# A change to a kernel

A Trainium2 kernel in raw Bass. Each change is traced through the code before it is run; then its result is given, and at the end why.

## The inputs

From the reference program:

~~~python
kernel_name = 'mk_seq_preln_d2_jaxref_r4_5c98be'
~~~

The reference program's inputs, by name, type and shape:

~~~text
L0_attn_x: float32 [8, 1024, 256]
L0_attn_Wq: float32 [256, 256]
L0_attn_Wk: float32 [256, 256]
L0_attn_Wv: float32 [256, 256]
L0_ffn_w_gate: float32 [704, 256]
L0_ffn_w_up: float32 [704, 256]
L0_ffn_w_down: float32 [256, 704]
L1_attn_Wq: float32 [256, 256]
L1_attn_bq: float32 [256]
L1_attn_Wk: float32 [256, 256]
L1_attn_bk: float32 [256]
L1_attn_Wv: float32 [256, 256]
L1_attn_bv: float32 [256]
L1_attn_Wo: float32 [256, 256]
L1_attn_bo: float32 [256]
L1_attn_proj: float32 [64, 16]
L1_attn_W1: float32 [1024, 256]
L1_attn_b1: float32 [1024]
L1_attn_W2: float32 [256, 1024]
L1_attn_b2: float32 [256]
L1_attn_g2: float32 [256]
L1_attn_be2: float32 [256]
L1_attn_g3: float32 [256]
L1_attn_be3: float32 [256]
L1_ffn_ln_gamma: float32 [256]
L1_ffn_ln_beta: float32 [256]
L1_ffn_fc1_q: int32 [256, 1024]
L1_ffn_fc1_scales: float32 [2, 1024]
L1_ffn_fc1_bias: float32 [1024]
L1_ffn_fc2_q: int32 [1024, 256]
L1_ffn_fc2_scales: float32 [8, 256]
L1_ffn_fc2_bias: float32 [256]
~~~

## The kernel

This version passes the check below. Parts that the changes do not touch are left out, as marked.

~~~python
from contextlib import ExitStack
import numpy as np
import concourse.bass as bass
from concourse import mybir
F32 = mybir.dt.float32
F32R = mybir.dt.float32r
I32 = mybir.dt.int32
ALU = mybir.AluOpType
ACT = mybir.ActivationFunctionType
AX = mybir.AxisListType
P = 128
B, S, D = 8, 1024, 256
KD = D // P
TB = S // P
T = B * TB
EPS = 1e-5
BANK = 512
MASKED = -1e30
BLK = 16
FF = 704
# ... lines 21 to 27 left out
class Tally:
    def __init__(self, eng, sem, per=0):
        self.eng, self.sem, self.per, self.base, self.n = eng, sem, per, 0, 0
    def turn(self, i):
# ... lines 32 to 35 left out
    def wait(self):
        self.eng.wait_ge(self.sem, self.base + self.n)
    def close(self):
        assert self.n == self.per, (self.n, self.per)
class Core:
    def __init__(self, nc, ctx):
# ... lines 42 to 44 left out
        self.ident = self.sbuf("ident", [P, P])
# ... lines 46 to 56 left out
        sem = self.sem_scope.enter_context(self.nc.semaphore(name))
# ... lines 58 to 60 left out
        before = self.sem_scope, self.sems
# ... lines 62 to 64 left out
        for sem in self.finished[1]:
# ... lines 66 to 68 left out
class Moments:
    STEPS = 6
    def __init__(self, core, name, n):
# ... lines 72 to 76 left out
        self.steps = n + self.STEPS
# ... lines 78 to 93 left out
class Fp4:
# ... lines 95 to 104 left out
    def scales(self, dve, step, v, slot):
        step.add(dve.tensor_reduce(self.amax[:, :], self.blocked(v), AX.X, ALU.max, apply_absolute_value=True))
# ... lines 107 to 122 left out
class Fp4Weights:
    PIECES = B
# ... lines 125 to 147 left out
    def vector(self, dve, tally, b, stage):
        if stage == 0:
            tally.turn(b)
# ... lines 151 to 154 left out
            dve.sem_inc(self.scaled, 1)
# ... lines 156 to 162 left out
    def divide(self, pool, b):
        pool.wait_ge(self.scaled, b + 1)
        pool.sem_inc(self.core.waited, 1)
        self.fp4.divide(pool, self.piece(b), 0).then_inc(self.divided, 1)
    def restore(self, pool, b):
        pool.wait_ge(self.rounded, b + 1)
        pool.sem_inc(self.core.waited, 1)
        self.fp4.restore(pool, self.piece(b), 0).then_inc(self.quantised, 1)
def split(dve, parts, value, step):
    hi, lo = parts
    step.add(dve.tensor_copy(hi, value))
    step.wait()
    step.add(dve.tensor_tensor(lo, value, hi.bitcast(F32), ALU.subtract))
# ... lines 176 to 179 left out
def part(pair, *index):
    return tuple(a[index] for a in pair)
def tiles_of(dram):
    return dram.rearrange("b s d -> (b s) d").rearrange("(t p) d -> p t d", p=P)
def make_constants(core, pool, made):
    ident = core.ident
    pool.memset(core.minus_half[:, :], -0.5).then_inc(made, 1)
    pool.memset(ident[:, :], 0.0).then_inc(made, 1)
    pool.wait_ge(made, 2)
    pool.affine_select(out=ident[:, :], in_=ident[:, :], compare_op=ALU.not_equal, fill=1.0,
# ... lines 190 to 194 left out
def attention_layer(core, dram, fp4_weights):
    nc = core.nc
    with ExitStack() as ctx:
        outer, core.ctx = core.ctx, ctx
        sbuf, psum, sem = core.sbuf, core.psum, core.sem
        x, ident = core.x, core.ident
        def pair(name, shape):
            return tuple(sbuf(f"a_{name}_{e}", shape, F32R) for e in ("hi", "lo"))
# ... lines 203 to 206 left out
        mask_r, ident_r = sbuf("a_mask_r", [P, P], F32R), sbuf("a_ident_r", [P, P], F32R)
# ... lines 208 to 215 left out
        probs = sbuf("a_probs", [P, 2, S])
        probsT = [pair(f"probsT{s}", [P, S]) for s in range(2)]
        neg_max = sbuf("a_neg_max", [P, TB])
        row_sum = sbuf("a_row_sum", [P, TB])
        inv_sum = sbuf("a_inv_sum", [P, TB])
        ps_score = psum("a_ps_score", [P, 4 * BANK])
        ps_turn = [psum(f"a_ps_turn{s}", [P, BANK]) for s in range(2)]
        ps_out = [psum(f"a_ps_out{s}", [P, BANK]) for s in range(2)]
        core.ctx = outer
        weights_loaded, weights_split = sem("a_weights_loaded"), sem("a_weights_split")
        x0_loaded, x_loaded = sem("a_x0_loaded"), sem("a_x_loaded")
        made, masked = sem("a_constants_made"), sem("a_mask_made")
        ln_step, next_step = sem("a_ln_step"), sem("a_next_step")
        next_var_ready, next_rstd_ready = sem("a_next_var_ready"), sem("a_next_rstd_ready")
        var_ready = sem("a_var_ready")
        rstd_ready = sem("a_rstd_ready")
        xn_ready = sem("a_xn_ready")
        turned = sem("a_turned")
        turned_hi = sem("a_turned_hi")
        turned_lo = sem("a_turned_lo")
        w_score_done, w_score_hi, w_score_lo = sem("a_w_score_done"), sem("a_w_score_hi"), sem("a_w_score_lo")
        proj_done = sem("a_proj_done")
        proj_hi, proj_lo = sem("a_proj_hi"), sem("a_proj_lo")
        score_done = sem("a_score_done")
        max_ready = sem("a_max_ready")
        probs_ready = sem("a_probs_ready")
        out_done = sem("a_out_done")
# ... lines 243 to 272 stand in the diff
                        for e in pieces:
                            front(b + 1, e[0], int(e[1:]))
                def beside(m):
                    if m == 0:
                        tile(b, "fp4", 0)
                    if 1 <= m < 5:
                        tile(b, "moments", m - 1)
                    if m == 4:
                        tile(b, "fp4", 1)
                    if m == 5:
# ... lines 283 to 304 stand in the diff
            def loop(eng):
                for m in range(7):
# ... lines 307 to 312 stand in the diff
                    body(b, False)
                body(B - 1, True)
            return loop
        block = ctx.enter_context(nc.Block())
        @block.sync
        def _(sync):
            load_x(core, sync, dram["x"], range(1), x0_loaded)
            for k, n in enumerate(("a_wq", "a_wk", "a_wvT")):
                sync.dma_start(raw[:, k], dram[n].rearrange("(c p) o -> p c o", p=P)).then_inc(weights_loaded, 16)
            load_x(core, sync, dram["x"], range(1, B), x_loaded)
            fp4_weights.load(sync, dram["f_gate"], dram["f_up"], dram["f_down"])
        @block.gpsimd
        def _(pool):
            make_constants(core, pool, made)
            pool.memset(mask[:, :], 0.0).then_inc(masked, 1)
            pool.wait_ge(masked, 1)
            pool.affine_select(out=mask[:, :], in_=mask[:, :], compare_op=ALU.is_ge, fill=MASKED,
                               base=0, pattern=[[-1, P]], channel_multiplier=1).then_inc(masked, 1)
            fp4_weights.clear(pool)
            def root(b):
                pool.wait_ge(var_ready, b + 1)
                pool.tensor_tensor(rstd[:, :], var_eps[:, :], core.minus_half[:, :], ALU.pow).then_inc(rstd_ready, 1)
                pool.wait_ge(rstd_ready, 2 * b + 1)
                pool.tensor_tensor(shift[:, :], moments.mean[:, :], rstd[:, :], ALU.mult).then_inc(rstd_ready, 1)
            def beside(b):
# ... lines 338 to 340 left out
                pool.sem_inc(core.waited, 1)
# ... lines 342 to 344 left out
                pool.sem_inc(core.waited, 1)
# ... lines 346 to 349 left out
            with pool.Fori(0, B - 1) as b:
                root(b + 1)
                beside(b)
            beside(B - 1)
        @block.vector
        def _(dve):
# ... lines 356 to 358 left out
            def take_moments(b, m):
                if m == 0:
                    step.turn(b)
                    if isinstance(b, int):
                        dve.wait_ge(x0_loaded, 16)
                    else:
                        dve.wait_ge(x_loaded, 16 * (B - 1))
                if m < 2:
                    for j in range(m * TB // 2, (m + 1) * TB // 2):
                        step.add(dve.bn_stats(moments.stats[:, j, :], x[:, bass.ds(b * TB + j, 1), :]))
                else:
                    step.wait()
                    moments.combine(dve, step, var_eps[:, :], EPS, sign=-1).then_inc(var_ready, 1)
                    step.close()
                    if isinstance(b, int):
                        split_weights()
            def split_weights():
                dve.wait_ge(weights_loaded, 48)
                for k, n in enumerate("qkv"):
                    split(dve, part(w[n], slice(None)), raw[:, k], split_tally)
                dve.wait_ge(made, 3)
                split_tally.add(dve.tensor_copy(ident_r[:, :], ident[:, :]))
                dve.wait_ge(masked, 2)
                split_tally.add(dve.tensor_copy(mask_r[:, :], mask[:, :]))
            def tile(b, what, i):
# ... lines 384 to 391 stand in the diff
                        hi, lo = part(probsT[s], slice(None), cols)
                        dve.wait_ge(turned_hi, use + 1)
                        dve.tensor_tensor(lo, ps_turn[probs_use(0, i, k) % 2][:, 0:cols.stop - cols.start],
                                          hi.bitcast(F32), ALU.subtract).then_inc(turned_lo, 1)
                elif what == "fp4":
                    fp4_weights.vector(dve, fp4_tally, b, i)
                elif what == "moments":
                    if i == 0:
                        next_tally.turn(b)
                        dve.wait_ge(x_updated, (b + 1) * TB + 2)
                        dve.sem_inc(core.waited, 1)
                    if i < 4:
                        for j in (2 * i, 2 * i + 1):
                            next_tally.add(dve.bn_stats(next_moments.stats[:, j, :], x[:, bass.ds(b * TB + j, 1), :]))
                    else:
                        next_tally.wait()
                        next_moments.combine(dve, next_tally, next_var_eps[:, :], EPS,
                                             mean=core.mean[:, bass.ds(b * TB, TB)], sign=-1).then_inc(next_var_ready, 1)
                        next_tally.close()
                elif what == "weigh":
                    dve.wait_ge(probs_ready, b * TB + i + 1)
                    dve.reciprocal(inv_sum[:, i:i + 1], row_sum[:, i:i + 1]).then_inc(inv_ready, 1)
                    dve.wait_ge(inv_ready, b * TB + i + 1)
                    dve.wait_ge(out_done, b * TB + i + 1)
                    xt = x[:, b * TB + i, :]
                    dve.scalar_tensor_tensor(xt, ps_out[s][:, 0:D], inv_sum[:, i:i + 1], xt,
                                             ALU.mult, ALU.add).then_inc(x_updated, 1)
            def front(b, what, m):
                if what == "n":
                    if m < 3:
                        take_moments(b, m)
                elif what == "w":
                    for c in range(KD):
                        dve.wait_ge(w_score_hi, c + 1)
                        dve.scalar_tensor_tensor(w_score[1][:, c, :], ps_score[:, c * BANK:c * BANK + D], D ** -0.5,
                                                 w_score[0][:, c, :].bitcast(F32), ALU.mult, ALU.subtract).then_inc(w_score_lo, 1)
                elif what == "t":
                    c, cols = xn_fill(m)
                    dve.wait_ge(turned_hi, xn_use(b, m) + 1)
                    dve.tensor_tensor(xnT[1][:, c, cols], ps_turn[m % 2][:, :], xnT[0][:, c, cols].bitcast(F32),
# ... lines 432 to 449 stand in the diff
                        cols = probs_cols(i, k)
                        act.wait_ge(turned, probs_use(b, i, k) + 1)
                        act.activation(probsT[s][0][:, cols], ps_turn[probs_use(0, i, k) % 2][:, 0:cols.stop - cols.start],
                                       ACT.Copy).then_inc(turned_hi, 1)
                elif what == "fp4" and i == 1:
                    fp4_weights.scalar(act, b)
            def front(b, what, m):
                if what == "n" and m >= 3:
                    act.wait_ge(rstd_ready, 2 * b + 2)
                    for j in range((m - 3) * TB // 4, (m - 2) * TB // 4):
                        act.activation(xn[:, j, :], x[:, b * TB + j, :], ACT.Identity, scale=rstd[:, j:j + 1],
                                       bias=shift[:, j:j + 1]).then_inc(xn_ready, 1)
                elif what == "w":
                    for c in range(KD):
                        act.wait_ge(w_score_done, c + 1)
                        act.activation(w_score[0][:, c, :], ps_score[:, c * BANK:c * BANK + D], ACT.Copy,
                                       scale=D ** -0.5).then_inc(w_score_hi, 1)
                elif what == "t":
                    c, cols = xn_fill(m)
                    act.wait_ge(turned, xn_use(b, m) + 1)
# ... lines 470 to 497 stand in the diff
                    for k in range(banks[i]):
# ... lines 499 to 505 stand in the diff
                    pe.wait_ge(x_updated, b * TB + i + 1)
                    for j in range(i + 1):
                        mm = product(pe, ps_out[s][:, 0:D], part(probsT[s], slice(None), slice(j * P, (j + 1) * P)),
                                     part(v, slice(None), j), start=(j == 0), stop=(j == i))
                    mm.then_inc(out_done, 1)
            def front(b, what, m):
                first = isinstance(b, int)
                if what == "w":
                    pe.wait_ge(weights_split, 8)
                    for c in range(KD):
                        for k in range(KD):
                            mm = product(pe, ps_score[:, c * BANK:c * BANK + D],
                                         part(w["q"], slice(None), k, slice(c * P, (c + 1) * P)),
                                         part(w["k"], slice(None), k), start=(k == 0), stop=(k == KD - 1))
                        mm.then_inc(w_score_done, 1)
                elif what == "t":
                    c, cols = xn_fill(m)
                    pe.wait_ge(xn_ready, b * TB + 4 * (m // 2) + 4)
                    wait_count(pe, turned_lo, xn_use(b, m) - 1)
                    for j in range(4):
                        mm = pe.transpose(ps_turn[m % 2][:, j * P:(j + 1) * P],
                                          xn[:, 4 * (m // 2) + j, c * P:(c + 1) * P], ident[:, :])
                    mm.then_inc(turned, 1)
# ... lines 529 to 555 stand in the diff
        eng.wait_ge(sem, value)
def pipeline(eng, turns, phases, unroll=2, between={}):
    depth = max(lag for lag, _ in phases)
    first = -(-(depth + 2) // unroll) * unroll
    end = turns - (turns - first) % unroll
    def alone(s):
        for lag, run in phases:
            if 0 <= s - lag < turns:
                run(s - lag, (s - lag) % unroll)
    for s in range(first):
        alone(s)
        if s in between:
            between[s]()
    with eng.Fori(0, (end - first) // unroll) as i:
        for k in range(unroll):
            for lag, run in phases:
                run(i * unroll + (first + k - lag), (k - lag) % unroll)
    for s in range(end, turns + depth):
        alone(s)
def fp4_layer(core, dram, weights, performer_raw):
    nc = core.nc
    with ExitStack() as ctx:
        outer, core.ctx = core.ctx, ctx
        sbuf, psum, sem = core.sbuf, core.psum, core.sem
        x, ident = core.x, core.ident
        def pair(name, shape):
            return tuple(sbuf(f"f_{name}_{e}", shape, F32R) for e in ("hi", "lo"))
        gate_w, up_w = pair("gate_w", [P, KD, FF]), pair("up_w", [P, KD, FF])
        down_w = pair("down_w", [P, KF, D])
        with ExitStack() as prep:
            core.ctx = prep
            ps_w = [core.psum(f"f_ps_w{s}", [P, BANK]) for s in range(4)]
# ... lines 588 to 591 left out
            for raw_w, w in ((weights.gate, gate_w), (weights.up, up_w)):
                for c in range(KD):
                    for r0, r1 in ((0, full), (full, KF)):
                        moves = [(raw_w[0:min(P, FF - r * P), r, c * P:(c + 1) * P], (r - r0) * P) for r in range(r0, r1)]
                        c0, c1 = r0 * P, min(FF, r1 * P)
                        fills.append((moves, P, c1 - c0, part(w, slice(None), c, slice(c0, c1))))
            for r in range(KF - 1):
                moves = [(weights.down[:, c, r * P:(r + 1) * P], c * P) for c in range(D // P)]
                fills.append((moves, P, D, part(down_w, slice(None), r)))
            moves = [(weights.down[:, c, FF - P:FF], c * P) for c in range(D // P)]
            fills.append((moves, P, D, part(down_w, slice(None), KF - 1)))
# ... lines 603 to 607 left out
            def _(dve):
                for n, (moves, rows, cols, w) in enumerate(fills):
                    dve.wait_ge(w_hi, n + 1)
                    dve.tensor_tensor(w[1], ps_w[n % 4][0:rows, 0:cols], w[0].bitcast(F32), ALU.subtract).then_inc(w_lo, 1)
# ... lines 612 to 616 left out
            def _(pe):
                pe.wait_ge(weights.quantised, weights.PIECES + 1)
                for n, (moves, rows, cols, w) in enumerate(fills):
                    wait_count(pe, w_lo, n - 3)
                    for src, at in moves:
                        mm = pe.transpose(ps_w[n % 4][0:rows, at:at + src.shape[0]], src,
                                          ident[0:src.shape[0], 0:src.shape[0]])
                    mm.then_inc(w_turned, 1)
            @block.scalar
            def _(act):
                for n, (moves, rows, cols, w) in enumerate(fills):
                    act.wait_ge(w_turned, n + 1)
                    act.activation(w[0], ps_w[n % 4][0:rows, 0:cols], ACT.Copy).then_inc(w_hi, 1)
# ... lines 630 to 640 left out
        ps_gate = psum("f_ps_gate", [P, 2, BANK])
        ps_up = psum("f_ps_up", [P, 2, BANK])
        ps_n = psum("f_ps_n", [P, G * KD * P])
        ps_h = psum("f_ps_h", [P, 2 * BANK])
# ... lines 645 to 679 left out
        def _(dve):
            n_tally, h_tally = Tally(dve, n_step, 4), Tally(dve, h_step, 4)
            n_round, h_round = Tally(dve, n_round_step, 1), Tally(dve, h_round_step, 1)
            def scales_n(t, s):
                n_tally.turn(t)
# ... lines 685 to 688 left out
                dve.sem_inc(n_scaled, 1)
            def round_n(t, s):
                n_round.turn(t)
# ... lines 692 to 702 left out
            def scales_h(t, s):
                h_tally.turn(t)
# ... lines 705 to 708 left out
                dve.sem_inc(h_scaled, 1)
            def round_h(t, s):
                h_round.turn(t)
# ... lines 712 to 770 left out
        def _(pe):
            def turn_n(t, s):
                pe.wait_ge(n_quantised, t + 1)
                wait_count(pe, n_lo, t)
                for j in range(G):
                    for c in range(KD):
                        k = j * KD + c
                        mm = pe.transpose(ps_n[:, k * P:(k + 1) * P],
                                          n_q[s][:, j * D + c * P:j * D + (c + 1) * P], ident[:, :])
                mm.then_inc(n_turned, 1)
            def widen(j, which):
                w, ps, done, read = ((gate_w, ps_gate, gate_done, silu_ready), (up_w, ps_up, up_done, h_ready))[which]
                def phase(t, s):
                    pe.wait_ge(n_lo, t + 1)
                    wait_count(pe, read, G * t + j)
                    for a in range(2):
                        for c in range(KD):
                            k = j * KD + c
                            mm = product(pe, ps[:, a, 0:FH], part(n_T[s], slice(None), slice(k * P, (k + 1) * P)),
                                         part(w, slice(None), c, slice(a * FH, (a + 1) * FH)),
# ... lines 791 to 793 left out
            def turn_h(j):
                def phase(t, s):
                    pe.wait_ge(h_quantised, t + 1)
                    wait_count(pe, h_lo, 2 * (G * t + j))
                    for c in range(KF):
                        at = j * FF + min(c * P, FF - P)
                        mm = pe.transpose(ps_h[:, c * P:(c + 1) * P], h_q[s][:, at:at + P], ident[:, :])
                    mm.then_inc(h_turned, 1)
                return phase
            def narrow(j):
                def phase(t, s):
# ... lines 805 to 808 left out
                    for c in range(KF - 1):
                        product(pe, out, part(h_T[j], slice(None), slice(c * P, (c + 1) * P)), part(down_w, slice(None), c),
# ... lines 811 to 847 left out
def performer_attention(core, dram, attn_dram, raw, mlp_raw):
    nc = core.nc
    outer = core.ctx
    with ExitStack() as ctx:
        core.ctx = ctx
        sbuf, psum = core.sbuf, core.psum
        x, ident, mean, rstd = core.x, core.ident, core.mean, core.rstd
        def pair(name, shape):
            return tuple(sbuf(f"{name}_{e}", shape, F32R) for e in ("hi", "lo"))
# ... lines 857 to 864 left out
        with ExitStack() as prep:
# ... lines 866 to 885 left out
            def _(dve):
# ... lines 887 to 890 left out
                split(dve, part(proj, slice(None)), raw.proj[:, :], step)
# ... lines 892 to 907 left out
        squares = sbuf("p_squares", [P, 2, KD, BANK])
# ... lines 909 to 925 left out
        ps_turn = psum("p_ps_turn", [P, 2 * BANK])
        ps_feat = [psum(f"p_ps_feat{s}", [P, 2 * BANK]) for s in range(2)]
        ps_a = psum("p_ps_a", [P, BANK])
        ps_b = psum("p_ps_b", [P, BANK])
        core.ctx = outer
        sem = core.sem
# ... lines 932 to 937 left out
        proj_done = sem("p_proj_done")
# ... lines 939 to 955 left out
        def _(sync):
            mlp_raw.load_w1(sync, dram)
            for s in range(2):
                sync.sem_inc(attn_stored[s], 1)
            with sync.Fori(0, B) as b:
# ... lines 961 to 964 left out
            for s in range(2):
                sync.wait_ge(attn_stored[s], 16 * B * TB // 4 + 1)
        @block.gpsimd
        def _(pool):
            def tile_of_v(i):
                return v[:, i].rearrange("p h w -> p (h w)")
            with pool.Fori(0, B) as b:
# ... lines 972 to 987 left out
        FRONT = ["t0 t1", "t2 t3 k0", "k1 k2", "k3 v0", "v1 s0 v2", "v3 s1 f0", "f1 f2", "f3 f4", "f5 f6 f7"]
        def front_pieces(slot):
            return [(e[0], int(e[1:])) for e in FRONT[slot].split()]
        def bank_of(fill):
            half, c = fill // 2, fill % 2
            return (ps_feat[half][:, c * BANK:(c + 1) * BANK], slice(half * BANK, (half + 1) * BANK), c)
        def run(tail, merged):
            def loop(eng):
                merged(None, 0)
                with eng.Fori(0, B - 1) as b:
                    tail(b, False)
                    merged(b, b + 1)
                tail(B - 1, True)
                merged(B - 1, None)
            return loop
        @block.vector
        def _(dve):
# ... lines 1005 to 1008 left out
            def statistics(b, tiles):
                if tiles[0] == 0:
                    ln.turn(b)
# ... lines 1012 to 1024 left out
            def split_proj(b, k, fill):
                bank, cols, c = bank_of(fill)
                dve.wait_ge(kq_hi, b * 8 + 4 * k + fill + 1)
                dve.scalar_tensor_tensor(kqT[1][:, c, cols], bank, bias["kq"[k]][:, c:c + 1],
                                         kqT[0][:, c, cols].bitcast(F32), ALU.add, ALU.subtract).then_inc(kq_lo, 1)
            def front(b, what, m):
                if what == "t":
                    half, c = m // 2, m % 2
                    cols = slice(half * BANK, (half + 1) * BANK)
                    dve.wait_ge(nT_hi, b * 4 + m + 1)
                    dve.tensor_tensor(nT[1][:, c, cols], ps_turn[:, c * BANK:(c + 1) * BANK],
                                      nT[0][:, c, cols].bitcast(F32), ALU.subtract).then_inc(nT_lo, 1)
                elif what == "k":
                    split_proj(b, 0, m)
                elif what == "v":
                    dve.wait_ge(proj_done, b * 12 + 4 + m + 1)
# ... lines 1041 to 1048 left out
                elif what == "f":
                    dve.wait_ge(kf_copied, b * TB + m + 1)
                    small_k.add(dve.tensor_reduce(kmax[:, m, :], kf[:, m, :].rearrange("p (h m) -> p h m", h=HEADS),
                                                  AX.X, ALU.max))
# ... lines 1053 to 1063 left out
            def merged(b_out, b_front):
                if b_out is not None:
                    small_o.turn(b_out)
                if b_front is not None:
                    small_k.turn(b_front)
                for i in range(SLOTS):
# ... lines 1070 to 1075 left out
                    if b_front is not None:
                        for what, m in front_pieces(i):
                            front(b_front, what, m)
# ... lines 1079 to 1082 left out
            def tail(b, last):
                small_k.turn(b)
                small_k.n = TB
                small_k.wait()
                small_t.turn(b)
                dve.tensor_reduce(kmax_all[:, :], kmax[:, :, :].rearrange("p t h -> p h t"),
                                  AX.X, ALU.max).then_inc(kmax_ready, 1)
                split_proj(b, 1, 0)
                dve.wait_ge(kmax_turned, b + 1)
                small_t.add(dve.tensor_reduce(stab_col[:, :], ps_b[0:HEADS, 0:P], AX.X, ALU.max))
                small_t.wait()
                dve.tensor_scalar(stab_diag[:, :], ident[0:HEADS, 0:HEADS], stab_col[:, :], None,
# ... lines 1095 to 1106 left out
                for i in range(TB):
# ... lines 1108 to 1110 left out
                    small_t.add(dve.tensor_reduce(q_shift[:, s, :], f, AX.X, ALU.max))
# ... lines 1112 to 1127 left out
                for r in range(2):
                    rows = slice(r * M, (r + 1) * M)
# ... lines 1130 to 1140 left out
        def _(act):
            act.sem_inc(attn_copied, 1)
            def project(b, k, fill):
                bank, cols, c = bank_of(fill)
                act.wait_ge(proj_done, b * 12 + 8 * k + fill + 1)
                act.activation(kqT[0][:, c, cols], bank, ACT.Identity, bias=bias["kq"[k]][:, c:c + 1])
                act.activation(squares[:, fill // 2, c, :], bank, ACT.Square,
                               bias=bias["kq"[k]][:, c:c + 1]).then_inc(kq_hi, 1)
            def front(b, what, m):
                if what == "t":
                    half, c = m // 2, m % 2
                    act.wait_ge(n_turned, b * 4 + m + 1)
                    act.activation(nT[0][:, c, half * BANK:(half + 1) * BANK], ps_turn[:, c * BANK:(c + 1) * BANK],
# ... lines 1154 to 1159 left out
            def merged(b_out, b_front):
                for i in range(SLOTS):
# ... lines 1162 to 1168 left out
                    for what, m in pieces[:1]:
                        front(b_front, what, m)
# ... lines 1171 to 1175 left out
                    for what, m in pieces[1:]:
                        front(b_front, what, m)
# ... lines 1178 to 1192 left out
        def _(pe):
            def project(name, fill):
                bank, cols, c = bank_of(fill)
                for k in range(KD):
                    mm = product(pe, bank, part(w[name], slice(None), k, slice(c * P, (c + 1) * P)),
                                 part(nT, slice(None), k, cols), start=(k == 0), stop=(k == KD - 1))
                mm.then_inc(proj_done, 1)
            def half_squares(b, ps, k, half):
                pe.wait_ge(kq_hi, b * 8 + 4 * k + 2 * half + 2)
                for j in range(4):
                    t = 4 * half + j
                    for c in range(KD):
                        mm = pe.matmul(ps[:, t * HEADS:(t + 1) * HEADS], squares[:, half, c, j * P:(j + 1) * P],
                                       square_sum[:, c, :], start=(c == 0), stop=(c == KD - 1))
                mm.then_inc(halfsq_done, 1)
            def features(i):
                for c in range(KD):
                    mm = product(pe, ps_feat[i % 2][:, c * BANK:(c + 1) * BANK],
                                 part(kqT, slice(None), c, slice(i * P, (i + 1) * P)), part(proj, slice(None)))
                return mm
            def front(b, what, m, b_out, slot):
                if what == "t":
                    half, c = m // 2, m % 2
                    pe.wait_ge(n_ready, b * TB + 4 * half + 4)
# ... lines 1217 to 1220 left out
                    for j in range(4):
                        mm = pe.transpose(ps_turn[:, c * BANK + j * P:c * BANK + (j + 1) * P],
                                          n[:, 4 * half + j, c * P:(c + 1) * P], ident[:, :])
# ... lines 1224 to 1227 left out
                elif what == "v":
                    pe.wait_ge(kq_lo, b * 8 + m + 1)
                    bank = bank_of(m)[0]
                    for u in range(2):
                        t = 2 * m + u
                        for k in range(KD):
                            mm = product(pe, bank[:, u * D:(u + 1) * D], part(nT, slice(None), k, slice(t * P, (t + 1) * P)),
                                         part(w["v"], slice(None), k), start=(k == 0), stop=(k == KD - 1))
                    mm.then_inc(proj_done, 1)
# ... lines 1237 to 1246 left out
            def merged(b_out, b_front):
                if b_out is not None:
                    pe.wait_ge(ctx_copied, 2 * b_out + 2)
                for i in range(SLOTS):
                    pieces = front_pieces(i) if b_front is not None else []
                    j = i - 1
                    if b_out is not None and j >= 0:
                        pe.wait_ge(mixed_ready, b_out * TB + j + 1)
                        pe.wait_ge(attn_copied, b_out * TB + j + 1)
                        for c in range(KD):
                            mm = pe.transpose(ps_b[:, c * P:(c + 1) * P], mixed[j % 2][:, c * P:(c + 1) * P], ident[:, :])
# ... lines 1258 to 1266 left out
                    for what, m in pieces[:1]:
                        front(b_front, what, m, b_out, i)
                    if b_out is not None and j >= 0:
                        pe.wait_ge(mixedT_lo, b_out * TB + j + 1)
                        for c in range(KD):
                            mm = product(pe, ps_b[:, 0:D], part(mixedT[j % 2], slice(None), slice(c * P, (c + 1) * P)),
                                         part(wo, slice(None), c), start=(c == 0), stop=(c == KD - 1))
                        mm.then_inc(attn_done, 1)
                    for what, m in pieces[1:]:
                        front(b_front, what, m, b_out, i)
            def tail(b, last):
# ... lines 1278 to 1282 left out
                pe.transpose(ps_b[0:HEADS, 0:P], kmax_all[:, :], ident[:, :]).then_inc(kmax_turned, 1)
# ... lines 1284 to 1289 left out
                for half in range(2):
                    half_squares(b, ps_a, 1, half)
                for i in range(TB + 2):
# ... lines 1293 to 1298 left out
                    if i >= 2:
# ... lines 1300 to 1302 left out
                        for k in range(PAIRS):
                            mm = pe.transpose(ps_turn[:, k * P:(k + 1) * P], qf[i % 2][:, k * P:(k + 1) * P], ident[:, :])
# ... lines 1305 to 1325 left out
GM = 4
# ... lines 1327 to 1329 left out
class Mlp:
    N, WIDE, Z = 1, 2, 3
    def __init__(self, core, name, func):
        def pair(n, shape):
            return tuple(core.sbuf(f"{name}_{n}_{e}", shape, F32R) for e in ("hi", "lo"))
        self.core, self.name, self.func, self.pair = core, name, func, pair
        self.w1, self.w2 = pair("w1", [P, KD, FM]), pair("w2", [P, FC, D])
        self.b1 = core.sbuf(f"{name}_b1", [P, FC])
        self.scale, self.shift = core.sbuf(f"{name}_scale", [P, KD]), core.sbuf(f"{name}_shift", [P, KD])
    def allocate(self, outer):
        core, name = self.core, self.name
        self.n = [core.sbuf(f"{name}_n{s}", [P, GM, D]) for s in range(2)]
        self.h = core.sbuf(f"{name}_h", [P, KD, BANK])
        self.h2 = [self.pair(f"h{s}", [P, KD, BANK]) for s in range(2)]
        self.a = [core.sbuf(f"{name}_a{s}", [P, BANK]) for s in range(RING)]
        self.a2 = self.pair("a", [P, FC, BANK])
        self.ps_n = core.psum(f"{name}_ps_n", [P, KD * BANK])
        self.ps_wide = [core.psum(f"{name}_ps_wide{s}", [P, BANK]) for s in range(2)]
# ... lines 1348 to 1360 left out
    def wait_z(self, eng, t):
        eng.wait_ge(self.z_added, FC * (t + 1))
    def tensor(self, pe):
        ident = self.core.ident
        def turn_n(t, s):
            pe.wait_ge(self.n_ready, t + 1)
            for c in range(KD):
                wait_count(pe, self.h_ready, KD * (t - 1) + c + 1)
                for j in range(GM):
                    mm = pe.transpose(self.ps_n[:, c * BANK + j * P:c * BANK + (j + 1) * P],
                                      self.n[s][:, j, c * P:(c + 1) * P], ident[:, :])
                mm.then_inc(self.n_turned, 1)
        def widen(f):
            def phase(t, s):
                if f == 0:
                    if isinstance(t, int) and t == 0:
# ... lines 1377 to 1379 left out
                for c in range(KD):
                    mm = product(pe, self.ps_wide[f % 2][:, :], part(self.w1, slice(None), c, slice(f * P, (f + 1) * P)),
                                 part(self.h2[s], slice(None), c), start=(c == 0), stop=(c == KD - 1))
                mm.then_inc(self.wide_done, 1)
            return phase
        def narrow(f):
            def phase(t, s):
                if f == 0:
                    if isinstance(t, int) and t == 0:
# ... lines 1389 to 1391 left out
                for j in range(GM):
                    hi, lo = part(self.a2, slice(None), f, slice(j * P, (j + 1) * P))
                    z = self.ps_z[s][:, j * D:(j + 1) * D]
                    for k, (a, w) in enumerate(((hi, self.w2[0]), (hi, self.w2[1]), (lo, self.w2[0]))):
# ... lines 1396 to 1407 left out
    def scalar(self, act, w1, w2, vectors_ready):
# ... lines 1409 to 1411 left out
        def scale_n(t, s):
            for c in range(KD):
                act.wait_ge(self.n_turned, KD * t + c + 1)
                wait_count(act, self.h_lo, KD * (t - 1) + c + 1)
                act.activation(self.h[:, c, :], self.ps_n[:, c * BANK:(c + 1) * BANK], ACT.Identity,
# ... lines 1417 to 1429 left out
        high_weights(0, w1, self.w1)
        pipeline(act, NM, phases, between={0: vectors_ready, 1: lambda: high_weights(1, w2, self.w2)})
    def low_weights(self, dve, k, w):
        hi, lo = (self.w1, self.w2)[k]
        dve.wait_ge(self.w_hi, k + 1)
        dve.tensor_tensor(lo[:, :, :], w, hi[:, :, :].bitcast(F32), ALU.subtract).then_inc(self.w_lo, 1)
    def split_h(self, dve, first=False):
        def phase(t, s):
            if isinstance(t, int) and t == 0 and not first:
                return
            for c in range(KD):
                hi, lo = part(self.h2[s], slice(None), c)
# ... lines 1442 to 1454 left out
class MlpRaw:
    def __init__(self, raw):
        self.w1 = raw[:, 0:KD * FM].rearrange("p (c o) -> p c o", c=KD)
        self.w2 = raw[:, KD * FM:KD * FM + FC * D].rearrange("p (c o) -> p c o", c=FC)
# ... lines 1459 to 1461 left out
    def load_w1(self, sync, dram):
        sync.dma_start(self.w1[:, :, :], dram["m_w1T"].rearrange("(c p) o -> p c o", p=P)).then_inc(self.w1_loaded, 16)
    def load_q(self, sync, dram):
        for to, of in ((self.w1[:, :, :].bitcast(I32), dram["d_q1"].rearrange("(c p) o -> p c o", p=P)),
                       (self.w2[:, :, :].bitcast(I32), dram["d_q2"].rearrange("(c p) o -> p c o", p=P))):
            sync.dma_start(to, of).then_inc(self.q_loaded, 16)
def performer_mlp(core, dram, attn_dram, raw):
    nc, outer = core.nc, core.ctx
    with ExitStack() as ctx:
# ... lines 1471 to 1485 left out
        sem = core.sem
# ... lines 1487 to 1497 left out
        def _(sync):
            def load_weights():
# ... lines 1500 to 1505 left out
                sync.dma_start(raw.w2[:, :, :], dram["m_w2T"].rearrange("(c p) o -> p c o", p=P)).then_inc(w2_loaded, 16)
# ... lines 1507 to 1538 left out
        def _(dve):
            Y_MADE = GM + 1 + y_moments.steps
            y_tally, o_tally = Tally(dve, y_step, Y_MADE + GM), Tally(dve, o_step, 1 + o_moments.steps + GM)
            def make_y(t, s):
                y_tally.turn(t)
# ... lines 1544 to 1555 left out
            def normalise_y(t, s):
                y_tally.turn(t)
# ... lines 1558 to 1565 left out
                dve.sem_inc(mlp.n_ready, 1)
            def take_z(t, s):
                o_tally.turn(t)
# ... lines 1569 to 1573 left out
                dve.sem_inc(mlp.z_read, 1)
                o_moments.take(dve, o_tally, [o[:, j, :] for j in range(GM)])
                o_moments.combine(dve, o_tally, o_var[:, :], EPS).then_inc(o_var_ready, 1)
            def update_x(t, s):
                o_tally.turn(t)
# ... lines 1579 to 1589 left out
            def split_first_h():
                dve.wait_ge(w2_loaded, 16)
                dve.sem_inc(mlp.w_ready, 1)
# ... lines 1593 to 1595 left out
            def split_w2(t, s):
                if isinstance(t, int) and t == 1:
                    mlp.low_weights(dve, 1, raw.w2[:, :, :])
            dve.wait_ge(raw.w1_loaded, 16)
            dve.sem_inc(mlp.w_ready, 1)
            mlp.low_weights(dve, 0, raw.w1[:, :, :])
# ... lines 1602 to 1608 left out
        def _(act):
            mlp.scalar(act, raw.w1[:, :, :], raw.w2[:, :, :], lambda: act.wait_ge(vectors_loaded, 16 * 8))
# ... lines 1611 to 1614 left out
def dequantised_mlp(core, dram, out_dram, raw):
    nc, outer = core.nc, core.ctx
    with ExitStack() as ctx:
# ... lines 1618 to 1629 left out
        sem = core.sem
# ... lines 1631 to 1661 left out
        def _(dve):
            VARIANCE = moments.steps + 1
            STEPS = VARIANCE + 1 + GM + 2
            tally = Tally(dve, step_done, STEPS)
            def statistics(t, s):
                tally.turn(t)
# ... lines 1668 to 1673 left out
            def normalise(t, s):
                tally.turn(t)
                tally.n = VARIANCE + 1
                if isinstance(t, int) and t == 0:
                    dve.wait_ge(scale1_loaded, 16)
                    dequantise(raw.w1, scale1)
                if isinstance(t, int) and t == 1:
                    dve.wait_ge(scale2_loaded, 16)
                    dequantise(raw.w2, scale2)
# ... lines 1683 to 1688 left out
                dve.sem_inc(mlp.n_ready, 1)
# ... lines 1690 to 1696 left out
            def take_z(t, s):
# ... lines 1698 to 1703 left out
                dve.sem_inc(out_ready, 1)
# ... lines 1705 to 1712 left out
            def split_w2(t, s):
                if isinstance(t, int) and t == 1:
# ... lines 1715 to 1751 left out
def program(nc, d):
    with ExitStack() as ctx:
# ... lines 1754 to 1756 left out
        attn = nc.dram_tensor("attn", [B, S, D], F32).ap()
# ... lines 1758 to 1764 left out
def kernel(**inputs):
# ... lines 1766 to 1772 left out
    dram["out"] = nc.dram_tensor("out", (B, S, D), F32, kind="ExternalOutput").ap()
# ... lines 1774 to 1776 left out
~~~

## The check

Each version is built for the chip and then run in the instruction-level simulator with its race detector on. The run must end, and the outputs must be finite and agree with the reference within bounds. A version can fail by a data race, a semaphore race, a deadlock, NaN or inf, wrong values, a read of memory that it has not written, or a refusal by the build. The simulator fills memory that was never written with NaN and refuses most reads of bytes that still belong to an earlier tile.

## Change 1, to the kernel above

~~~diff
--- before.py
+++ after.py
@@ -243,30 +243,44 @@
         inv_ready = sem("a_inv_ready")
         x_updated = sem("a_x_updated")
         banks = [(i + 1 + 3) // 4 for i in range(TB)]
-        FILLS = 8
         USES = sum(banks) + 4
+        LAST = banks[TB - 1]
+        FILLS = [("q", 0), ("q", 1), ("v", 0), ("v", 1), ("q", 2), ("q", 3), ("v", 2), ("v", 3)]
         def probs_use(b, i, k):
-            return 4 + b * USES + sum(banks[:i]) + k
+            if i < TB - 1:
+                return b * USES + 4 + LAST + sum(banks[:i]) + k
+            ends = isinstance(b, int) and b == B - 1
+            return (b + 1) * USES + (0 if ends else 2) + k
         def xn_use(b, m):
-            return b * USES + m
+            return b * USES + (m if m < 2 else m + LAST)
+        def first_bank(i):
+            return i if banks[i] == 1 else 2 * (i % 2)
+        def probs_at(i):
+            return slice(BANK * (i // 2 % 2) if banks[i] == 1 else 0, None)
         def xn_fill(m):
             return m % 2, slice((m // 2) * BANK, (m // 2 + 1) * BANK)
         def proj_fill(m):
             bank = ps_score[:, (m % 4) * BANK:(m % 4 + 1) * BANK]
-            if m < 4:
-                c, half = m % 2, m // 2
+            what, n = FILLS[m]
+            if what == "q":
+                c, half = n % 2, n // 2
                 return bank, part(qT, slice(None), c, slice(half * BANK, (half + 1) * BANK))
-            return bank, tuple(e[:, 2 * (m - 4):2 * (m - 4) + 2, :].rearrange("p t d -> p (t d)") for e in v)
+            return bank, tuple(e[:, 2 * n:2 * n + 2, :].rearrange("p t d -> p (t d)") for e in v)
         def probs_cols(i, k):
             return slice(k * BANK, min((i + 1) * P, (k + 1) * BANK))
-        MOMENTS = ["", "", "", "n0", "n1", "n2", "n3 n4", "n5 n6"]
-        def schedule(tile, front):
+        AHEAD = ["", "", "n0", "n1", "n2", "n3 n4", "n5 n6", ""]
+        TILES = ["", "", "s2 t0", "s3 w0 t1", "s4 w1 t2", "s5 w2 t3 w3 t4", "s6 w4 t5", "s7 t6 w5"]
+        STEPS = {"s": "scores", "t": "turn", "w": "weigh"}
+        def skip_uses(eng, sem):
+            eng.wait_ge(sem, 2)
+            eng.sem_inc(sem, LAST)
+        def schedule(tile, front, skip_turn):
             def projections(b, beside):
-                for m in range(FILLS):
+                for m in range(len(FILLS)):
                     front(b, "p", m)
-                    if m == 6:
-                        tile(b, "scores", 0)
                     beside(m)
+                tile(b, "scores", 0)
+                tile(b, "scores", 1)
             def body(b, last):
                 def ahead(*pieces):
                     if not last:
@@ -283,22 +297,17 @@
                         tile(b, "moments", 4)
                     if m == 7:
                         tile(b, "fp4", 2)
-                for i in range(1, TB):
-                    tile(b, "scores", i)
-                    if i == TB - 1:
-                        tile(b, "turn", i - 1)
-                    if i >= 2:
-                        tile(b, "weigh", i - 2)
-                    if i < TB - 1:
-                        tile(b, "turn", i - 1)
-                    ahead(*MOMENTS[i].split())
+                for i in range(2, TB):
+                    for e in TILES[i].split():
+                        tile(b, STEPS[e[0]], int(e[1:]))
+                    ahead(*AHEAD[i].split())
+                ahead("t0", "t1")
                 tile(b, "turn", TB - 1)
                 tile(b, "weigh", TB - 2)
-                ahead("t0", "t1")
+                ahead("t2", "t3")
                 tile(b, "weigh", TB - 1)
-                ahead("t2", "t3")
                 if last:
-                    for m in range(FILLS):
+                    for m in range(len(FILLS)):
                         beside(m)
                 else:
                     projections(b + 1, beside)
@@ -307,6 +316,8 @@
                     front(0, "n", m)
                 front(0, "w", 0)
                 for m in range(4):
+                    if m == 2:
+                        skip_turn(eng)
                     front(0, "t", m)
                 projections(0, lambda m: None)
                 with eng.Fori(0, B - 1) as b:
@@ -384,8 +395,8 @@
                 s = i % 2
                 if what == "scores":
                     dve.wait_ge(score_done, b * TB + i + 1)
-                    dve.tensor_reduce(neg_max[:, i:i + 1], ps_score[:, 2 * s * BANK:2 * s * BANK + (i + 1) * P],
-                                      AX.X, ALU.max, negate=True).then_inc(max_ready, 1)
+                    at = first_bank(i) * BANK
+                    dve.tensor_reduce(neg_max[:, i:i + 1], ps_score[:, at:at + (i + 1) * P], AX.X, ALU.max, negate=True).then_inc(max_ready, 1)
                 elif what == "turn":
                     for k in range(banks[i]):
                         use, cols = probs_use(b, i, k), probs_cols(i, k)
@@ -432,18 +443,21 @@
                                       ALU.subtract).then_inc(turned_lo, 1)
                 else:
                     bank, (hi, lo) = proj_fill(m)
-                    dve.wait_ge(proj_hi, b * FILLS + m + 1)
+                    dve.wait_ge(proj_hi, b * len(FILLS) + m + 1)
                     dve.tensor_tensor(lo, bank, hi.bitcast(F32), ALU.subtract).then_inc(proj_lo, 1)
             dve.sem_inc(x_updated, 2)
             dve.sem_inc(fp4_weights.quantised, 1)
-            schedule(tile, front)(dve)
+            schedule(tile, front, lambda eng: skip_uses(eng, turned_lo))(dve)
         @block.scalar
         def _(act):
             def tile(b, what, i):
                 s = i % 2
                 if what == "scores":
                     act.wait_ge(max_ready, b * TB + i + 1)
-                    act.activation(probs[:, s, 0:(i + 1) * P], ps_score[:, 2 * s * BANK:2 * s * BANK + (i + 1) * P],
+                    if i in (4, 5):
+                        act.wait_ge(turned, probs_use(b, i - 2, 0) + 1)
+                    at = first_bank(i) * BANK
+                    act.activation(probs[:, s, probs_at(i)][:, 0:(i + 1) * P], ps_score[:, at:at + (i + 1) * P],
                                    ACT.Exp, bias=neg_max[:, i:i + 1], accum_out=row_sum[:, i:i + 1]).then_inc(probs_ready, 1)
                 elif what == "turn":
                     for k in range(banks[i]):
@@ -470,28 +484,28 @@
                     act.activation(xnT[0][:, c, cols], ps_turn[m % 2][:, :], ACT.Copy).then_inc(turned_hi, 1)
                 elif what == "p":
                     bank, (hi, lo) = proj_fill(m)
-                    act.wait_ge(proj_done, b * FILLS + m + 1)
+                    act.wait_ge(proj_done, b * len(FILLS) + m + 1)
                     act.activation(hi, bank, ACT.Copy).then_inc(proj_hi, 1)
-            schedule(tile, front)(act)
+            schedule(tile, front, lambda eng: skip_uses(eng, turned_hi))(act)
         @block.tensor
         def _(pe):
             def tile(b, what, i):
                 s = i % 2
                 if what == "scores":
-                    if i >= 2:
-                        pe.wait_ge(probs_ready, b * TB + i - 1)
+                    at = first_bank(i) * BANK
+                    if i < 4:
+                        pe.wait_ge(proj_lo, b * len(FILLS) + 5 + i)
                     else:
-                        pe.wait_ge(proj_lo, b * FILLS + 6 + 2 * i)
+                        pe.wait_ge(probs_ready, b * TB + (2 if i == 4 else i - 1))
                     for k in range(banks[i]):
                         cols = probs_cols(i, k)
-                        out = ps_score[:, 2 * s * BANK + cols.start:2 * s * BANK + cols.stop]
+                        out = ps_score[:, at + cols.start:at + cols.stop]
                         last_bank = k == banks[i] - 1
                         for c in range(KD):
                             mm = product(pe, out, part(qT, slice(None), c, slice(i * P, (i + 1) * P)),
                                          part(xnT, slice(None), c, cols), start=(c == 0), stop=(c == KD - 1 and not last_bank))
                         if last_bank:
-                            at = 2 * s * BANK + i * P
-                            mm = pe.matmul(ps_score[:, at:at + P], ident_r[:, :], mask_r[:, :], start=False, stop=True)
+                            mm = pe.matmul(ps_score[:, at + i * P:at + (i + 1) * P], ident_r[:, :], mask_r[:, :], start=False, stop=True)
                     mm.then_inc(score_done, 1)
                 elif what == "turn":
                     pe.wait_ge(probs_ready, b * TB + i + 1)
@@ -499,7 +513,7 @@
                         pe.wait_ge(turned_lo, probs_use(b, i, k) - 1)
                         for j in range(4 * k, min(i + 1, 4 * k + 4)):
                             mm = pe.transpose(ps_turn[probs_use(0, i, k) % 2][:, (j % 4) * P:(j % 4 + 1) * P],
-                                              probs[:, s, j * P:(j + 1) * P], ident[:, :])
+                                              probs[:, s, probs_at(i)][:, j * P:(j + 1) * P], ident[:, :])
                         mm.then_inc(turned, 1)
                 elif what == "weigh":
                     pe.wait_ge(turned_lo, probs_use(b, i, banks[i] - 1) + 1)
@@ -529,27 +543,28 @@
                 elif what == "p":
                     if first and m == 0:
                         pe.wait_ge(w_score_lo, KD)
-                    if m in (0, 2):
-                        pe.wait_ge(turned_lo, xn_use(b, m + 1) + 1)
+                    if m in (0, 4):
+                        pe.wait_ge(turned_lo, xn_use(b, 1 + m // 2) + 1)
                     if m >= 4:
-                        pe.wait_ge(proj_lo, b * FILLS + m - 3)
+                        pe.wait_ge(proj_lo, b * len(FILLS) + m - 3)
                     elif not first:
                         pe.wait_ge(probs_ready, b * TB - 1 + m // 2)
                     bank = proj_fill(m)[0]
-                    if m < 4:
-                        c, half = m % 2, m // 2
+                    what, n = FILLS[m]
+                    if what == "q":
+                        c, half = n % 2, n // 2
                         for k in range(KD):
                             mm = product(pe, bank, part(w_score, slice(None), k, slice(c * P, (c + 1) * P)),
                                          part(xnT, slice(None), k, slice(half * BANK, (half + 1) * BANK)),
                                          start=(k == 0), stop=(k == KD - 1))
                     else:
                         for u in range(2):
-                            t = 2 * (m - 4) + u
+                            t = 2 * n + u
                             for k in range(KD):
                                 mm = product(pe, bank[:, u * D:(u + 1) * D], part(xnT, slice(None), k, slice(t * P, (t + 1) * P)),
                                              part(w["v"], slice(None), k), start=(k == 0), stop=(k == KD - 1))
                     mm.then_inc(proj_done, 1)
-            schedule(tile, front)(pe)
+            schedule(tile, front, lambda eng: skip_uses(eng, turned))(pe)
         core.ctx = outer
 def wait_count(eng, sem, value):
     if not (isinstance(value, int) and value <= 0):
~~~

### Trace

1. The hunks, in order.
- Constants: `FILLS` becomes a list of q and v fills. `probs_use`, `xn_use` renumber the `ps_turn` uses (`turned`, `turned_hi`, `turned_lo`). `first_bank` places scores in `ps_score`, and `probs_at` places them in `probs`. `skip_uses` is new, and `schedule` gets a third argument.
- Body: `TILES` and `AHEAD` reorder scores, turn, weigh and the norm pieces. `t0 t1` go before turn 7 and `t2 t3` before weigh 7. Scores 0 and 1 move after all projections.
- Start: `skip_turn(eng)` runs before `t2` of turn 0.
- DVE: the max reads at `first_bank(i)`; `proj_hi` waits use `len(FILLS)`.
- ACT: the exp reads and writes at the new places, with an added wait on `turned` for tiles 4 and 5.
- PE scores: new banks and new waits on `proj_lo` and `probs_ready`.
- PE turn: reads the new `probs` place.
- PE projections: new order, with `turned_lo` waits at m 0 and 4.

2. Use numbers. `banks` is 1,1,1,1,2,2,2,2, so the sum is 12, `USES` 16 and `LAST` 2. For b=0 the order is t0=0, t1=1, skip 2 and 3, t2=4, t3=5. Turns 0 to 3 are 6 to 9, turn 4 is 10,11, turn 5 is 12,13, turn 6 is 14,15. Next come t0=16, t1=17, turn 7 of b=0 = 16+2+k = 18,19, t2=20, t3=21, and turn 0 of b=1 = 22. The issue order has no gap. In the last body b is the integer 7: turn 6 is 126,127 and, with no `t0 t1`, turn 7 is 128,129. That is the `ends` case. Parity: `probs_use(0, 7, k) % 2` is k, and 128+k has the same parity; t2 and t3 keep parity m. Bank and number agree everywhere.

3. Does the skip corrupt a semaphore? PE does `eng.wait_ge(sem, 2)` then adds 2 to `turned`; ACT does so on `turned_hi`, DVE on `turned_lo`. Each adds to the semaphore its own engine increments, after both real increments have landed. PE's t2 waits `turned_lo >= 3`; the value goes 2 to 4 only after lo 0 and lo 1 are complete, so bank 0 is free. t3 waits 4, also met by the skip, and bank 1's lo 1 was complete. ACT's wait for t2 is `turned >= 5`, which needs 2+2+1. The waits for 2 are met before the skip can fire. No wait has two possible sources.

4. Score banks. Tiles 0 to 3 get banks 0 to 3; tiles 4 and 6 get 0 and 1; tiles 5 and 7 get 2 and 3. Tile i<4 waits `proj_lo >= 8b+5+i`, so fill m=4+i, whose bank is i, has been read by ACT and DVE. Tile 4 waits `probs_ready >= 8b+2`: tiles 0 and 1 are read out. Tile 5 waits 8b+4: tiles 2 and 3. Tiles 6 and 7 wait 8b+5 and 8b+6: tiles 4 and 5. DVE's max precedes ACT's exp through `max_ready`. The furthest reach is tile 7, 1024+1024=2048 columns, the tensor's end. The mask matmul of tile 3 is at 1536+384, inside bank 3; of tile 4 at 512, inside bank 1. A tile's first matmul in each bank still has `start`; the Trainium skill's PSUM page says that clears the bits of the whole bank, and no two open groups share a bank here.

5. Projections into the banks. For b+1, m=0,1 wait `probs_ready >= 8(b+1)-1`, so tile 6 is out of banks 0 and 1; m=2,3 wait 8(b+1), tile 7. Fills 4 to 7 wait `proj_lo >= 8b+m-3`, the fill four earlier. Inputs: q0, q1, v0, v1 read only `xnT` columns 0 to 511, from t0 and t1, and m=0 waits for lo of t1 (16b+2). q2, q3, v2, v3 read the second half; m=4 waits 16b+6, past t3. Is q ready for scores 0? Tile 0 waits for five lows, covering m=0,1. Tile 4 needs q2 and q3, and scores 3 earlier waited for all eight. Weigh 0 follows scores 3, so all of `v` is ready. All closed.

6. `probs` overlap. Each slot has 1024 columns. Tiles 0,1 occupy from 0; tiles 2,3 from 512, ending at 896 and 1024. Tile 4 writes 0 to 639 of slot 0, over tiles 0 and 2. Can the exp overwrite tile 2 before its transposes? ACT waits `turned >= probs_use(b, 2, 0) + 1` = 16b+9, the completion of turn 2, and turn 0 is earlier on PE. Tile 5 likewise waits for turn 3. Tiles 6 and 7 follow ACT's own turn 4 and turn 5, which waited on `turned`. Scores 0 to 3 of b+1 follow turns 6 and 7 on ACT. Tiles 2 and 3 do not touch tiles 0 and 1. Every overwrite is covered.

7. Does that wait deadlock? ACT at s4 waits for PE turn 2. PE's order is s4, w1, t2. s4 needs `probs_ready` 8b+2, w1 needs lo of turn 1 (slot 3 of the list), and t2 needs `probs_ready` 8b+3 and `turned_lo >= 16b+7`, lo of turn 0. None needs exp 4. At s5 ACT waits for PE turn 3 after s5 and w2: w2 needs lo of turn 2, whose ACT part precedes ACT's s5, and `x_updated >= 8b+3`, with the initial 2 meaning weigh 0. DVE's max for s5 comes before its w2. Turn 3 needs lo of use 16b+7. No cycle.

8. Reordered turn and weigh. `probsT[s]` for turn i must follow weigh i-2 on PE. The list gives w0 before t2, w1 before t3, w2 before t4, w3 before t5, w4 before t6, w5 before turn 7; weighs 6 and 7 end the body before t0 and t1 of b+1. The Trainium skill's TensorE page says MATMULs complete in program order, so ACT's `turned` wait covers those reads. `ps_out`: weigh i waits `x_updated >= 8b+i+1`, with base 2 meaning weigh i-2 is consumed; w3 follows DVE's w1, w5 follows w3. The waits in turn and weigh point backwards in the common order.

9. Norm pieces one slot earlier. `n0` to `n2` run at slots 2 to 4, `n3` to `n6` at 5 and 6. ACT's `n3` needs `rstd_ready`; Pool's `root(b + 1)` needs only `var_ready` from slot 4 and follows `beside(b-1)`, whose waits are fed in the previous body. `var_eps`, `rstd`, `shift` and `xn` were last read before t3 of the previous body, which DVE waited for. `xnT` is overwritten by t0 after s7: t0's transposes stand behind s7 on PE. t0's wait, `turned_lo >= 16(b+1)-1`, is met by turn 6 k=0. t2's wait, 16(b+1)+3, is met by turn 7 k=0. `qT` and `v` are rewritten only after `proj_done`, issued behind scores 7 and weigh 7.

10. Operands. The nested `probs[:, s, probs_at(i)][:, ...]` slices an AP, as `bank[:, u * D:(u + 1) * D]` does. The register expressions are linear in b. Engines and memories do not change, and no space is added. The bodies of the omitted `fp4_weights` lines are unseen, but their order within `beside` is unchanged.

11. Weighing: no fault found. The riskiest new access is exp 4 and 5 over the packed `probs` of tiles 2 and 3, closed by `act.wait_ge(turned, probs_use(b, i - 2, 0) + 1)`. The remaining doubt is the race detector's view of the skip increments, which step 3 orders. The forecast is a pass.

Verdict before the run: it passes the check (chance of passing: 86 in 100).

### Result

The version passed the check. It also gave the right result on a Trainium2 chip.

## Why change 1 passed

A near version deadlocked:

~~~text
DeadlockException: Deadlock detected!
simulate(): machine quiescent with 27 timeline(s) still parked — deadlock:
  core 0 I-1000: parked on SemWait { wait: SyncWait { sync_type: semaphore, id: 122, ant_name: Some("a_turned"), wait_mode: sem_ge_imm, wait_value: Some(131), wait_reg: None }, receive_overhead_ns: 8 }
  core 0 I-140: parked on SemWait { wait: SyncWait { sync_type: semaphore, id: 104, ant_name: Some("f_w_scaled"), wait_mode: sem_ge_imm, wait_value: Some(8), wait_reg: None }, receive_overhead_ns: 8 }
[cut]
~~~

From that version to this one:

~~~diff
--- before.py
+++ after.py
@@ -248,5 +248,8 @@
         FILLS = [("q", 0), ("q", 1), ("v", 0), ("v", 1), ("q", 2), ("q", 3), ("v", 2), ("v", 3)]
         def probs_use(b, i, k):
-            return (b + 1) * USES + 2 + k if i == TB - 1 else b * USES + 4 + LAST + sum(banks[:i]) + k
+            if i < TB - 1:
+                return b * USES + 4 + LAST + sum(banks[:i]) + k
+            ends = isinstance(b, int) and b == B - 1
+            return (b + 1) * USES + (0 if ends else 2) + k
         def xn_use(b, m):
             return b * USES + (m if m < 2 else m + LAST)
~~~

The riskiest place is the numbering of `ps_turn` uses in the final body, where `ahead` emits nothing. For earlier turns `t0` and `t1` take two uses before turn 7, so its use is `(b + 1) * USES + 2 + k`. In the last body they are absent: turn 6 ends at use 127 and turn 7 must be 128 and 129. `ends = isinstance(b, int) and b == B - 1` picks offset 0 there.

The near version kept offset 2 and counted 130 and 131. ACT's `act.wait_ge(turned, probs_use(b, i, k) + 1)` then asks for 131, the value parked on `a_turned` in the message. PE's `pe.wait_ge(turned_lo, probs_use(b, i, k) - 1)` would ask for 129 while only 128 lows have come, so PE likely stops first and never turns tile 7. The parked `f_w_scaled` wait of 8 is likely downstream.

With 128, PE asks for 127 and ACT for 129, both reachable. The rule comes from the code and the message: a `wait_ge` count must be one that the increments actually issued can reach. Bank parity survives, since 128 and 130 are both even. The packed `probs` slots are held by `act.wait_ge(turned, probs_use(b, i - 2, 0) + 1)`.

The trace in hindsight. Step 2 decided it: it numbered turn 7 of the last body 128 and 129 and named the `ends` case, whose absence is the near version's fault. Step 8 writes t0 and t1 for turns 0 and 1, as `TILES` does, and not for the pieces in `ahead("t0", "t1")`, which stand before turn 7 and weigh 6. Read so, weighs 6 and 7 do precede turns 0 and 1 of b+1 and the `probsT` conclusion stands, although the projections of b+1 still follow weigh 7 in the body. Step 9 is false where it has `xn` last read before t3: t3's own transposes read it, and ACT's wait on `turned` for t3 covers that read before its next `n3`. Step 9 also leans on left-out lines of `beside` on Pool. The result settles the open doubt of step 11: the simulator's race detector accepts the skip increments.

To carry over. When a reordering renumbers semaphore uses by closed formula, recount the numbers for the peeled last trip, where pieces of the next turn are absent, as well as for the first and a middle trip.
